# Extra TensorE matmuls early in the attn1 head loop to keep the PE clock up

A Trainium2 kernel in raw Bass, reviewed for correctness before it was run.

## The reference

~~~python
import numpy as np
import jax
import jax.numpy as jnp
def _softmax(x, axis=-1):
    return jax.nn.softmax(x, axis=axis)
def _gelu(x):
    return jax.nn.gelu(x, approximate=True)
def _silu(x):
    return jax.nn.silu(x)
def _sigmoid(x):
    return jax.nn.sigmoid(x)
def _layernorm(x, axis=-1, eps=1e-05):
    m = jnp.mean(x, axis=axis, keepdims=True)
    v = jnp.var(x, axis=axis, keepdims=True)
    return (x - m) / jnp.sqrt(v + eps)
def _scatter_add(tgt, idx, src, axis=0):
    return tgt.at[idx].add(src)
def _segment_sum(src, seg, n):
    return jax.ops.segment_sum(src, seg, n)
kernel_name = 'mk_macaron_d2_jaxref_r8_098385'
def setup_inputs(seed: int=0):
    np.random.seed(seed)
    _w = jnp.asarray
    def _L0_attn_setup():
        import jax, jax.numpy as jnp
        import numpy as np
        import math
        D = 32
        N = 256
        B = 8
        N_PLUS_1 = 256
        key = jax.random.key(seed)
        k1, k2, k3, k4, k5 = jax.random.split(key, 5)
        scale = 1.0 / math.sqrt(D)
        return {'Z_in': jax.random.normal(k1, (B, D + 1, N), dtype=jnp.float32), 'A_l': jax.random.normal(k2, (D, D), dtype=jnp.float32) * scale, 'r_l': jax.random.normal(k3, (1,), dtype=jnp.float32), 'B_l': jax.random.normal(k4, (D, D), dtype=jnp.float32) * scale, 'C_l': jax.random.normal(k5, (D, D), dtype=jnp.float32) * scale}
    _L0_attn_in = _L0_attn_setup()
    def _L0_ffn_setup():
        import jax, jax.numpy as jnp
        import numpy as np
        H = 256
        I = 1024
        MI = 128
        E = 8
        K = 2
        B, S = (2, 128)
        EPS = 1e-06
        ROOT = H ** (-0.5)
        def _rms(x, w=None, eps=EPS):
            ms = jnp.mean(x * x, axis=-1, keepdims=True) + eps
            y = x * jax.lax.rsqrt(ms)
            return y * w if w is not None else y
        def _gelu_tanh(x):
            return jax.nn.gelu(x, approximate=True)
        key = jax.random.key(seed)
        ks = jax.random.split(key, 10)
        s = 0.02
        return {'hidden_states': jax.random.normal(ks[0], (B, S, H), jnp.float32), 'rn_pre1': jnp.ones((H,), jnp.float32), 'rn_pre2': jnp.ones((H,), jnp.float32), 'rn_post1': jnp.ones((H,), jnp.float32), 'rn_post2': jnp.ones((H,), jnp.float32), 'rn_post': jnp.ones((H,), jnp.float32), 'w_gate': jax.random.normal(ks[1], (H, I), jnp.float32) * s, 'w_up': jax.random.normal(ks[2], (H, I), jnp.float32) * s, 'w_down': jax.random.normal(ks[3], (I, H), jnp.float32) * s, 'router_w': jax.random.normal(ks[4], (H, E), jnp.float32) * s, 'router_scale': jnp.ones((H,), jnp.float32), 'per_expert_scale': jnp.ones((E,), jnp.float32), 'we_gate': jax.random.normal(ks[5], (E, H, MI), jnp.float32) * s, 'we_up': jax.random.normal(ks[6], (E, H, MI), jnp.float32) * s, 'we_down': jax.random.normal(ks[7], (E, MI, H), jnp.float32) * s}
    _L0_ffn_in = _L0_ffn_setup()
    def _L1_attn_setup():
        import jax, jax.numpy as jnp
        import numpy as np
        HIDDEN = 256
        HEADS = 16
        HEAD_DIM = HIDDEN // HEADS
        KV_DIM = 128
        SLOPE = 0.0625
        def alibi_bias(seq_len):
            i = jnp.arange(seq_len)[:, None]
            j = jnp.arange(seq_len)[None, :]
            return jnp.where(j <= i, -SLOPE * (i - j).astype(jnp.float32), -jnp.inf)
        key = jax.random.key(seed)
        ks = jax.random.split(key, 6)
        B, S = (2, 256)
        s = 0.02
        return {'hidden_states': jax.random.normal(ks[0], (B, S, HIDDEN), jnp.float32), 'w_dkv': jax.random.normal(ks[1], (KV_DIM, HIDDEN), jnp.float32) * s, 'w_q': jax.random.normal(ks[2], (HIDDEN, HIDDEN), jnp.float32) * s, 'w_uk': jax.random.normal(ks[3], (HIDDEN, KV_DIM), jnp.float32) * s, 'w_uv': jax.random.normal(ks[4], (HIDDEN, KV_DIM), jnp.float32) * s, 'w_o': jax.random.normal(ks[5], (HIDDEN, HIDDEN), jnp.float32) * s}
    _L1_attn_in = _L1_attn_setup()
    def _L1_ffn_setup():
        import jax, jax.numpy as jnp
        import numpy as np
        TOP_K = 4
        key = jax.random.key(seed)
        k1, k2, k3, k4 = jax.random.split(key, 4)
        B, S, D, E, H, O = (4, 256, 256, 8, 128, 256)
        scale = 0.02
        return {'x': jax.random.normal(k1, (B, S, D), dtype=jnp.float32), 'wg': jax.random.normal(k2, (D, E), dtype=jnp.float32) * scale, 'w1': jax.random.normal(k3, (E, H, D), dtype=jnp.float32) * scale, 'w2': jax.random.normal(k4, (E, O, H), dtype=jnp.float32) * scale}
    _L1_ffn_in = _L1_ffn_setup()
    _d = {'L0_attn_Z_in': _L0_attn_in['Z_in'], 'L0_attn_A_l': _L0_attn_in['A_l'], 'L0_attn_r_l': _L0_attn_in['r_l'], 'L0_attn_B_l': _L0_attn_in['B_l'], 'L0_attn_C_l': _L0_attn_in['C_l'], 'L0_ffn_rn_pre1': _L0_ffn_in['rn_pre1'], 'L0_ffn_rn_pre2': _L0_ffn_in['rn_pre2'], 'L0_ffn_rn_post1': _L0_ffn_in['rn_post1'], 'L0_ffn_rn_post2': _L0_ffn_in['rn_post2'], 'L0_ffn_rn_post': _L0_ffn_in['rn_post'], 'L0_ffn_w_gate': _L0_ffn_in['w_gate'], 'L0_ffn_w_up': _L0_ffn_in['w_up'], 'L0_ffn_w_down': _L0_ffn_in['w_down'], 'L0_ffn_router_w': _L0_ffn_in['router_w'], 'L0_ffn_router_scale': _L0_ffn_in['router_scale'], 'L0_ffn_per_expert_scale': _L0_ffn_in['per_expert_scale'], 'L0_ffn_we_gate': _L0_ffn_in['we_gate'], 'L0_ffn_we_up': _L0_ffn_in['we_up'], 'L0_ffn_we_down': _L0_ffn_in['we_down'], 'L1_attn_w_dkv': _L1_attn_in['w_dkv'], 'L1_attn_w_q': _L1_attn_in['w_q'], 'L1_attn_w_uk': _L1_attn_in['w_uk'], 'L1_attn_w_uv': _L1_attn_in['w_uv'], 'L1_attn_w_o': _L1_attn_in['w_o'], 'L1_ffn_wg': _L1_ffn_in['wg'], 'L1_ffn_w1': _L1_ffn_in['w1'], 'L1_ffn_w2': _L1_ffn_in['w2']}
    _x0 = _d['L0_attn_Z_in']
    _d['L0_attn_Z_in'] = jax.random.normal(jax.random.fold_in(jax.random.key(seed), 1), (4, 256, 256), dtype=_x0.dtype)
    del _x0
    return _d
def reference(L0_attn_Z_in, L0_attn_A_l, L0_attn_r_l, L0_attn_B_l, L0_attn_C_l, L0_ffn_rn_pre1, L0_ffn_rn_pre2, L0_ffn_rn_post1, L0_ffn_rn_post2, L0_ffn_rn_post, L0_ffn_w_gate, L0_ffn_w_up, L0_ffn_w_down, L0_ffn_router_w, L0_ffn_router_scale, L0_ffn_per_expert_scale, L0_ffn_we_gate, L0_ffn_we_up, L0_ffn_we_down, L1_attn_w_dkv, L1_attn_w_q, L1_attn_w_uk, L1_attn_w_uv, L1_attn_w_o, L1_ffn_wg, L1_ffn_w1, L1_ffn_w2):
    def _L0_attn_ref(Z_in, A_l, r_l, B_l, C_l):
        import jax, jax.numpy as jnp
        import numpy as np
        import math
        D = 32
        N = 256
        B = 8
        N_PLUS_1 = 256
        X = Z_in[:, :D, :]
        Y = Z_in[:, D:, :]
        U = jnp.einsum('ij,bjn->bin', B_l, X)
        W = jnp.einsum('ij,bjn->bin', C_l, X)
        scores = jnp.einsum('bdn,bdm->bnm', U, W)
        att = jax.nn.relu(scores)
        att = att.at[:, N_PLUS_1 - 1, N_PLUS_1 - 1].set(0.0)
        X_att = jnp.einsum('bdn,bnm->bdm', X, att)
        X_out = X + jnp.einsum('ij,bjm->bim', A_l, X_att)
        Y_out = Y + r_l * jnp.einsum('bdn,bnm->bdm', Y, att)
        return jnp.concatenate([X_out, Y_out], axis=1)
    def _L0_ffn_ref(hidden_states, rn_pre1, rn_pre2, rn_post1, rn_post2, rn_post, w_gate, w_up, w_down, router_w, router_scale, per_expert_scale, we_gate, we_up, we_down):
        import jax, jax.numpy as jnp
        import numpy as np
        H = 256
        I = 1024
        MI = 128
        E = 8
        K = 2
        B, S = (2, 128)
        EPS = 1e-06
        ROOT = H ** (-0.5)
        def _rms(x, w=None, eps=EPS):
            ms = jnp.mean(x * x, axis=-1, keepdims=True) + eps
            y = x * jax.lax.rsqrt(ms)
            return y * w if w is not None else y
        def _gelu_tanh(x):
            return jax.nn.gelu(x, approximate=True)
        b, s, h = hidden_states.shape
        T = b * s
        dense_in = _rms(hidden_states, rn_pre1)
        dense_out = _gelu_tanh(dense_in @ w_gate) * (dense_in @ w_up) @ w_down
        dense_out = _rms(dense_out, rn_post1)
        x = hidden_states.reshape(T, h)
        xr = _rms(x) * router_scale * ROOT
        router_logits = xr @ router_w
        probs = jax.nn.softmax(router_logits, axis=-1)
        top_w, top_i = jax.lax.top_k(probs, K)
        top_w = top_w / jnp.sum(top_w, axis=-1, keepdims=True)
        top_w = top_w * per_expert_scale[top_i]
        aff = jnp.zeros((T, E), x.dtype).at[jnp.arange(T)[:, None], top_i].set(top_w)
        moe_in = _rms(hidden_states, rn_pre2).reshape(T, h)
        g = jnp.einsum('th,ehm->tem', moe_in, we_gate)
        u = jnp.einsum('th,ehm->tem', moe_in, we_up)
        eo = jnp.einsum('tem,emh->teh', _gelu_tanh(g) * u, we_down)
        moe_out = jnp.einsum('te,teh->th', aff, eo).reshape(b, s, h)
        moe_out = _rms(moe_out, rn_post2)
        return _rms(dense_out + moe_out, rn_post)
    def _L1_attn_ref(hidden_states, w_dkv, w_q, w_uk, w_uv, w_o):
        import jax, jax.numpy as jnp
        import numpy as np
        HIDDEN = 256
        HEADS = 16
        HEAD_DIM = HIDDEN // HEADS
        KV_DIM = 128
        SLOPE = 0.0625
        def alibi_bias(seq_len):
            i = jnp.arange(seq_len)[:, None]
            j = jnp.arange(seq_len)[None, :]
            return jnp.where(j <= i, -SLOPE * (i - j).astype(jnp.float32), -jnp.inf)
        B, S, _ = hidden_states.shape
        scale = HEAD_DIM ** (-0.5)
        c_kv = hidden_states @ w_dkv.T
        q = (hidden_states @ w_q.T).reshape(B, S, HEADS, HEAD_DIM)
        k = (c_kv @ w_uk.T).reshape(B, S, HEADS, HEAD_DIM)
        v = (c_kv @ w_uv.T).reshape(B, S, HEADS, HEAD_DIM)
        scores = jnp.einsum('bqhd,bkhd->bhqk', q, k) * scale
        scores = scores + alibi_bias(S)[None, None]
        attn = jax.nn.softmax(scores, axis=-1)
        out = jnp.einsum('bhqk,bkhd->bqhd', attn, v).reshape(B, S, HIDDEN)
        return out @ w_o.T
    def _L1_ffn_ref(x, wg, w1, w2):
        import jax, jax.numpy as jnp
        import numpy as np
        TOP_K = 4
        B, S, D = x.shape
        xt = x.reshape(B * S, D)
        gate = xt @ wg
        top_val, top_idx = jax.lax.top_k(gate, TOP_K)
        gs = jax.nn.softmax(top_val, axis=-1)
        gs_eff = jnp.ones_like(gs) + gs - jax.lax.stop_gradient(gs)
        h = jax.nn.relu(jnp.einsum('nd,ehd->neh', xt, w1))
        out_all = jnp.einsum('neh,eoh->neo', h, w2)
        out_k = jnp.take_along_axis(out_all, top_idx[:, :, None], axis=1)
        out = jnp.einsum('nk,nko->no', gs_eff, out_k)
        return out.reshape(B, S, -1)
    x = L0_attn_Z_in
    x = x + 0.5 * _L0_ffn_ref(_layernorm(x, axis=-1), L0_ffn_rn_pre1, L0_ffn_rn_pre2, L0_ffn_rn_post1, L0_ffn_rn_post2, L0_ffn_rn_post, L0_ffn_w_gate, L0_ffn_w_up, L0_ffn_w_down, L0_ffn_router_w, L0_ffn_router_scale, L0_ffn_per_expert_scale, L0_ffn_we_gate, L0_ffn_we_up, L0_ffn_we_down)
    x = x + _L0_attn_ref(_layernorm(x, axis=-1), L0_attn_A_l, L0_attn_r_l, L0_attn_B_l, L0_attn_C_l)
    x = x + 0.5 * _L0_ffn_ref(_layernorm(x, axis=-1), L0_ffn_rn_pre1, L0_ffn_rn_pre2, L0_ffn_rn_post1, L0_ffn_rn_post2, L0_ffn_rn_post, L0_ffn_w_gate, L0_ffn_w_up, L0_ffn_w_down, L0_ffn_router_w, L0_ffn_router_scale, L0_ffn_per_expert_scale, L0_ffn_we_gate, L0_ffn_we_up, L0_ffn_we_down)
    x = x + 0.5 * _L1_ffn_ref(_layernorm(x, axis=-1), L1_ffn_wg, L1_ffn_w1, L1_ffn_w2)
    x = x + _L1_attn_ref(_layernorm(x, axis=-1), L1_attn_w_dkv, L1_attn_w_q, L1_attn_w_uk, L1_attn_w_uv, L1_attn_w_o)
    x = x + 0.5 * _L1_ffn_ref(_layernorm(x, axis=-1), L1_ffn_wg, L1_ffn_w1, L1_ffn_w2)
    return x
_drawn_inputs = setup_inputs
def setup_inputs(seed=0):
    import zlib
    import numpy as np
    out = dict(_drawn_inputs(seed))
    spreads = {'L0_ffn_rn_pre1': (1.0, 0.2),
     'L0_ffn_rn_pre2': (1.0, 0.2),
     'L0_ffn_rn_post1': (1.0, 0.2),
     'L0_ffn_rn_post2': (1.0, 0.2),
     'L0_ffn_rn_post': (1.0, 0.2),
     'L0_ffn_router_scale': (1.0, 0.2),
     'L0_ffn_per_expert_scale': (1.0, 0.2)}
    factors = {'L1_attn_w_dkv': 8.0,
     'L1_attn_w_q': 8.0,
     'L1_attn_w_uk': 8.0,
     'L1_attn_w_uv': 8.0,
     'L1_attn_w_o': 8.0,
     'L1_ffn_wg': 8.0,
     'L1_ffn_w1': 8.0,
     'L1_ffn_w2': 8.0}
    for name, (base, spread) in spreads.items():
        noise = np.random.default_rng([zlib.crc32(name.encode()), seed]).standard_normal(out[name].shape)
        drawn = base * np.exp(spread * noise) if base else spread * noise
        out[name] = jnp.asarray(drawn.astype(out[name].dtype))
    for name, factor in factors.items():
        out[name] = (out[name] * factor).astype(out[name].dtype)
    return out
~~~

## The kernel before

This version passed the check below.

Parts that the change does not touch are left out, as marked.

~~~python
from collections import namedtuple
from contextlib import ExitStack
import concourse.bass as bass
from concourse import mybir
F32 = mybir.dt.float32
F32R = mybir.dt.float32r
U32 = mybir.dt.uint32
ALU = mybir.AluOpType
ACT = mybir.ActivationFunctionType
AX = mybir.AxisListType
P = 128
D = 256
TOKENS = 1024
TILES = TOKENS // P
BT = 4
BLK = BT * P
KC = D // P
E = 8
J0 = 8
U0 = J0 + E
U1 = E
LN_EPS = 1e-5
RMS_EPS = 1e-6
ROOT = float(D) ** -0.5
SA = 32
HEADS = 16
HD = D // HEADS
SLOT = 32
SEQ = 256
LAG = 2
STAGES = ["ffn0", "attn0", "ffn0", "ffn1", "attn1", "ffn1"]
NORMS = [(0, 0), (0, 1), (1, 0), (2, 0), (1, 1), (2, 1), (3, 0), (3, 1), (4, 0), (4, 1), (5, 0), (5, 1)]
HOSTED = (1, 2)
BY_ACT = 7
WA = 2 * D + 2 * P + D + D + 2 * D
W_Q, W_C, W_K, W_V, W_O = 0, 2 * D, 3 * D, 4 * D, 5 * D
PAIRS = HEADS // 2
PAIR = 2 * HD
K_ROWS = 3 * PAIR
ONE_COL = K_ROWS + 4
GROUP = 4
TURN = 7
SUM = 14
OUT_STEPS = (28, 30, 33, 35, 37, 39)
V_STEPS = (25, 41)
LN_STEPS = (57, 61)
Z_STEP = 66
HALF = PAIRS // 2
SLOTS = 16
STACKED = 16 * 9
HALVES = SLOTS // HALF
Stage = namedtuple("Stage", "s kind p gap k before after d0 d1")
FAR = 3.0e38
NA = 3
N_SETUP = 6
def program(nc, x_in, w0, w1, wr, pre, posts, att0, r0, ident_in, cap_in, iota_in, wa, rows_in, bias_in, split_out, out,
            stages=STAGES):
    with ExitStack() as ctx:
        def sb(name, shape, dt=F32):
            return ctx.enter_context(nc.sbuf_tensor(name, shape, dt))
        def sem(name):
            return ctx.enter_context(nc.semaphore(name))
        ps = ctx.enter_context(nc.psum_tensor("ps", [P, 8, 512], F32))
        x = sb("x", [P, TILES, D])
        z2 = sb("z", [P, 2, BT, D])
        zh = sb("zh", [P, KC, BLK], F32R)
        zl = sb("zl", [P, KC, BLK], F32R)
        w1_h = sb("w1_h", [P, E, 2 * D], F32R)
        w1_l = sb("w1_l", [P, E, 2 * D], F32R)
        NST = 2
        stage = sb("stage", [P, NST, 3 * D])
        stage1 = stage
        wr_raw = sb("wr_raw", [P, 2, KC, E])
        wr_h = sb("wr_h", [P, 2, KC, P], F32R)
        wr_l = sb("wr_l", [P, 2, KC, P], F32R)
        pre_c = sb("pre_c", [P, 3, KC])
        post_b = sb("post_b", [P, 3 * D + E])
        ident = sb("ident", [P, P])
        cap_c = sb("cap_c", [P, 1])
        iota_b = sb("iota_b", [P, BT * E])
        gel = sb("gel", [P, 2, BLK])
        act32 = sb("act32", [P, 2, BLK])
        ah = sb("ah", [P, NA, BLK], F32R)
        al = sb("al", [P, NA, BLK], F32R)
        macc = sb("macc", [P, BT, D])
        comb = sb("comb", [P, BT, D])
        tmp = sb("tmp", [P, BT, D])
        sq = sb("sq", [P, BT, D], mybir.dt.bfloat16)
        bn = sb("bn", [P, BT, 6])
        mv = sb("mv", [P, BT, 2])
        zs = sb("zs", [P, BT])
        mean_n = sb("mean_n", [P, BT])
        shift_z = sb("shift_z", [P, BT])
        zs_e = sb("zs_e", [P, BT])
        half = sb("half", [P, BT])
        ssq = sb("ssq", [P, 3, BT])
        ssq_e = sb("ssq_e", [P, 3, BT])
        rinv = sb("rinv", [P, 3, BT])
        small = sb("small", [SA, BLK])
        lgt = small[0:E, :]
        pxs = small[:, :].rearrange("p (s d) -> p s d", s=2)
        lg = sb("lg", [P, BT, E])
        mx = sb("mx", [P, BT, 8])
        mi = sb("mi", [P, BT, 8], U32)
        mif = sb("mif", [P, BT, 8])
        lsh = sb("lsh", [P, BT, E])
        lex = sb("lex", [P, BT, E])
        eq = sb("eq", [P, BT, E, 4])
        selm = sb("selm", [P, BT, E])
        em = sb("em", [P, BT, E])
        esum = sb("esum", [P, BT])
        erec = sb("erec", [P, BT])
        gs = sb("gs", [P, BT, E])
        gs1 = sb("gs1", [P, BT, E])
        aff = sb("aff", [P, 2, BT, E])
        a0 = sb("a0", [SA, 3 * SA])
        r0c = sb("r0c", [P, 1])
        m0 = sb("m0", [P, 2, P])
        pt = sb("pt", [SA, SA])
        mt = macc[:, :, :].rearrange("p (s c) d -> p s c d", c=2)
        att = comb[:, :, :].rearrange("p (s c) d -> p s c d", c=2)
        with ExitStack() as first:
            def sb0(name, shape, dt=F32R):
                return first.enter_context(nc.sbuf_tensor(name, shape, dt))
            w0u_h = sb0("w0u_h", [P, U0, KC, 2, P])
            w0u_l = sb0("w0u_l", [P, U0, KC, 2, P])
            w0d_h = sb0("w0d_h", [P, U0, D])
            w0d_l = sb0("w0d_l", [P, U0, D])
        wa_h = sb("wa_h", [P, WA], F32R)
        wa_l = sb("wa_l", [P, WA], F32R)
        bias = sb("bias", [P, 3 * P])
        ch = sb("ch", [P, BLK], F32R)
        cl = sb("cl", [P, BLK], F32R)
        qh = sb("qh", [P, 2, BLK], F32R)
        ql = sb("ql", [P, 2, BLK], F32R)
        kh, kl = ah, al
        qs = sb("qs", [P, SLOTS, SEQ], F32R)
        ks = sb("ks", [P, SLOTS, 2, SEQ], F32R)
        va = sb("va", [P, BT, HEADS, SLOT])
        pbt = sb("pbt", [P, 2, 4, 3 * P])
        shift = macc[:, :, :].rearrange("p t d -> p (t d)").rearrange("p (s c m) -> p s c m", s=2, c=4)
        wa_raw = va[:, :, :, :].rearrange("p t h s -> p (t h s)")[:, 0:WA]
        rows_raw = pbt[:, :, :, :].rearrange("p g j q -> p (g j q)")[K_ROWS:P, 0:2 * SEQ]
        ot = [b[:, :, :].rearrange("p s (g q) -> p (s g) q", q=SEQ) for b in (gel, act32)]
        on = comb[:, 0:2, :]
        oth, otl = [[t[:, i, :].rearrange("p (t c q) -> p t c q", t=2, c=KC) for t, i in ((a, 2), (a, 2), (a, 2), (q, 0))]
                    for a, q in ((ah, qh), (al, ql))]
        pad = sb("pad", [P, 2 * SEQ], F32R)
        mark = sb("mark", [P, 1])
        nmin = sb("nmin", [P, 2, 4, 2])
        rec = sb("rec", [P, 2, HEADS])
        x_in_s = [sem(f"x_loaded{b}") for b in range(3)]
        ident_s = sem("ident_loaded")
        pre_s = sem("pre_weights_loaded")
        const_s = sem("consts_loaded")
        stage_s = [sem(f"stage_loaded{i}") for i in range(NST)]
        out_s = sem("out_stored")
        x_half_s = sem("x_first_tiles_done")
        setup_pool = sem("setup_pool")
        wr_split = sem("router_split")
        w_hi = sem("weights_hi")
        w_lo = sem("weights_lo")
        bn_s = sem("ln_stats")
        mv_s = sem("ln_mean_var")
        zse_s = sem("ln_var_eps")
        zs_s = sem("ln_scale")
        mean_n_s = sem("ln_mean_negated")
        shift_z_s = sem("ln_shift")
        z_s = sem("z_ready")
        zt_s = sem("zt_ready")
        zh_s = sem("zh_ready")
        zl_s = sem("zl_ready")
        gu_s = sem("gate_up_ready")
        gelu_s = sem("gelu_ready")
        prod_s = sem("prod_ready")
        ah_s = sem("act_hi_ready")
        al_s = sem("act_lo_ready")
        down_s = sem("down_ready")
        acc_s = sem("moe_accumulated")
        h1_s = sem("hidden1_ready")
        ah1_s = sem("hidden1_hi_ready")
        al1_s = sem("hidden1_lo_ready")
        down1_s = sem("down1_ready")
        lgt_ps_s = sem("logits_t_in_psum")
        lgt_s = sem("logits_t_ready")
        lg_ps_s = sem("logits_in_psum")
        tk = sem("topk_steps")
        lsh_s = sem("logits_shifted")
        lex_s = sem("logits_exp")
        dsq_s = sem("dense_squares")
        msq_s = sem("moe_squares")
        csq_s = sem("sum_squares")
        rms_e_s = sem("rms_eps_added")
        rd_s = sem("dense_rms_ready")
        rm_s = sem("moe_rms_ready")
        rc_s = sem("sum_rms_ready")
        dn_s = sem("dense_normed")
        mn_s = sem("moe_normed")
        comb_s = sem("sum_ready")
        fin_s = sem("ffn_out_ready")
        x_s = [sem(f"x_done{b}") for b in range(2)]
        a0_set = sem("attn0_setup")
        pt_ps_s = sem("attn0_bc_in_psum")
        mt_ps_s = sem("attn0_mt_in_psum")
        px_ps_s = sem("attn0_px_in_psum")
        mt_s = sem("attn0_mt")
        px_s = sem("attn0_px")
        sc_ps_s = sem("attn0_scores_in_psum")
        att_s = sem("attn0_relu")
        attz_s = sem("attn0_corner")
        xz_s = sem("attn0_xz")
        o0_s = sem("attn0_out_in_psum")
        upd_s = sem("attn0_updated")
        wa_s = sem("attn1_weights_loaded")
        sel_in_s = sem("attn1_consts_loaded")
        zero_s = sem("k_stacks_zeroed")
        written_s = [[sem(f"{kind}_written{m}") for m in range(2)] for kind in "qk"]
        rows_s = sem("k_rows_rounded")
        pad_zero_s = sem("zeros_ready")
        pad_s = sem("k_rows_spread")
        stack_s = [sem(f"stacks_loaded{i}") for i in range(HALVES)]
        zth_ps = sem("half_zt_ready")
        zhh_s = sem("half_zh_ready")
        zlh_s = sem("half_zl_ready")
        wah_s = sem("attn1_weights_hi")
        wal_s = sem("attn1_weights_lo")
        q_ps = sem("q_in_psum")
        qh_s = sem("q_hi")
        ql_s = sem("q_lo")
        c_ps = sem("ckv_in_psum")
        ch_s = sem("ckv_hi")
# ... lines 232 to 289 left out
        WL = 4
        TK = 11
        PV_BANK = 5
        MISC_BANK, OUT_BANK = 6, 7
# ... lines 294 to 299 left out
        def v_bank(n):
            return OUT_BANK if n >= 2 else 2 + n
        def head(hd):
            return hd // 2 % SLOTS, hd % 2
# ... lines 304 to 308 left out
        def out_bank(n, t):
            return PV_BANK if t and n == 3 else OUT_BANK
        @block.sync
        def _(sp):
# ... lines 313 to 320 left out
            def write(b, m, kind):
                hi, lo, hi_s, lo_s = ((qh, ql, qh_s, ql_s), (kh, kl, kh_s, kl_s))[kind]
                sp.wait_ge(hi_s, 2 * b + m + 1)
                sp.wait_ge(lo_s, 2 * b + m + 1)
# ... lines 325 to 386 left out
        def _(pool):
# ... lines 388 to 424 left out
            def hidden_lo(st, b):
                for c in range(U1):
# ... lines 427 to 444 left out
                    if st.k + b == 1 and c >= U1 - WL and "attn1" in stages:
                        i = c - (U1 - WL)
                        cols = slice(i * WA // WL, (i + 1) * WA // WL)
                        if i == 0:
                            pool.wait_ge(wah_s, 1)
                        nc.gpsimd.tensor_tensor(wa_l[:, cols], wa_raw[:, cols], wa_h[:, cols].bitcast(F32),
                                                ALU.subtract).then_inc(wal_s, 1)
            def mask(hd):
# ... lines 453 to 485 left out
        def _(pe):
# ... lines 487 to 490 left out
            def transposes(p):
                pe.wait_ge(z_s, p + 1)
                if p == attn1_p + 1:
                    for done in (qh_s, ql_s):
                        pe.wait_ge(done, 2)
                    for done in (kh_s, kl_s):
                        pe.wait_ge(done, 1)
                if p == 0:
                    pe.wait_ge(ident_s, 16)
                for kc in range(KC):
                    for t in range(BT):
                        mm = pe.transpose(ps[:, kc, t * P:(t + 1) * P], z2[:, NORMS[p][1], t, kc * P:(kc + 1) * P],
                                          ident[:, :])
                    mm.then_inc(zt_s, 1)
            def logits_t(which, bank, first):
                if first:
                    pe.wait_ge(wr_split, 1)
                for kc in range(KC):
                    mm = split3(ps[:, bank, :], wr_h[:, which, kc, :], wr_l[:, which, kc, :],
                                zh[:, kc, :], zl[:, kc, :], kc == 0, kc == KC - 1)
                mm.then_inc(lgt_ps_s, 1)
            def logits(bank, n):
                pe.wait_ge(lgt_s, n + 1)
                for t in range(BT):
                    mm = pe.transpose(ps[:, bank, t * E:(t + 1) * E], lgt[:, t * P:(t + 1) * P], ident[0:E, 0:E])
                mm.then_inc(lg_ps_s, 1)
            def left_downs(st, b):
                if before(st, b) == "ffn0":
                    for i in (LAG, 1):
                        down0(units(st, b, "ffn0") - i)
                if before(st, b) == "ffn1":
                    for i in (LAG, 1):
                        down1(units(st, b, "ffn1") - i)
            def block_start(st, b):
                if before(st, b) == "ffn0":
                    pe.wait_ge(prod_s, units(st, b, "ffn0") - 1)
                if before(st, b) == "ffn1":
                    pe.wait_ge(ah1_s, units(st, b, "ffn1"))
                if before(st, b) != "attn1":
                    transposes(norm(st, b))
                left_downs(st, b)
            def split_ready(p):
                pe.wait_ge(zh_s, KC * zt_count(p))
                pe.wait_ge(zl_s, KC * zt_count(p))
            def ffn0(st):
                k = st.k
                for b in range(2):
                    for c in range(U0):
                        n, fb = U0 * (k + b) + c, k + b
                        if c == 0:
                            block_start(st, b)
                            split_ready(norm(st, b))
                        if fb == 0:
                            pe.wait_ge(w_hi, c + 1)
                            pe.wait_ge(w_lo, c + 1)
                        if n >= 2:
                            pe.wait_ge(prod_s, n - 1)
                        for g in range(2):
                            for kc in range(KC):
                                mm = split3(ps[:, 2 * (n % 2) + g, :], w0u_h[:, c, kc, g, :], w0u_l[:, c, kc, g, :],
                                            zh[:, kc, :], zl[:, kc, :], kc == 0, kc == KC - 1)
                        mm.then_inc(gu_s, 1)
                        if c == 1:
                            if fb:
                                pe.wait_ge(acc_s, E * fb - 1)
                            logits_t(0, 6, fb == 0)
                        if fb == 0 and c == 1:
                            pe.wait_ge(const_s, 16 * N_SETUP)
                            pe.matmul(ps[0:SA, 7, 0:SA], a0[:, 2 * SA:3 * SA], a0[:, SA:2 * SA], start=True, stop=True)\
                              .then_inc(pt_ps_s, 1)
                        if c == 3:
                            logits(6, routed["ffn0", fb])
                        a = hosted(fb)
                        if a is not None and c == 9:
                            attn0_out(a, 1)
                        if c >= LAG:
                            down0(n - LAG)
                        if a is not None and c == 6:
                            attn0_mt(a, 0)
                            attn0_px(a)
                        if a is not None and c == 7:
                            attn0_mt(a, 1)
                            attn0_scores(a, 0)
                        if a is not None and c == 8:
                            attn0_scores(a, 1)
                            attn0_out(a, 0)
            def down0(n):
                fb, c = divmod(n, U0)
                pe.wait_ge(ah_s, n + 1)
                pe.wait_ge(al_s, n + 1)
                if c == 0 and fb:
                    pe.wait_ge(acc_s, E * fb)
                if c == J0 and fb == 0 and "attn0" in stages:
                    pe.wait_ge(a0_set, 3)
                if c == J0:
                    pe.wait_ge(tk, TK * routed["ffn0", fb] + 1)
                    if hosted(fb) is not None:
                        pe.wait_ge(x_s[hosted(fb)], 2)
                if c == J0 + 1:
                    pe.wait_ge(dn_s, fb + 1)
                if c >= J0 + 2:
                    pe.wait_ge(acc_s, E * fb + c - J0 - 1)
                base = 4 if c < J0 or (c - J0) % 2 else 6
                for t in range(BT):
                    o = ps[:, base + t // 2, (t % 2) * D:(t % 2 + 1) * D]
                    start = (c == 0 and t % 2 == 0) if c < J0 else True
                    mm = split3(o, ah[:, n % NA, t * P:(t + 1) * P], al[:, n % NA, t * P:(t + 1) * P],
                                w0d_h[:, c, :], w0d_l[:, c, :], start, c >= J0 - 1, skip_group_check=c < J0)
                mm.then_inc(down_s, 1)
            def ffn1(st):
                k = st.k
                for b in range(2):
                    for c in range(U1):
                        n, fb = U1 * (k + b) + c, k + b
                        last_out = before(st, b) == "attn1"
                        if c == 0:
                            block_start(st, b)
                            if last_out:
                                out_back(3, 0)
                                out_back(3, 1)
                            split_ready(norm(st, b))
                            if before(st, b) == "ffn0":
                                pe.wait_ge(prod_s, U0 * f0)
                            if fb:
                                pe.wait_ge(tk, TK * routed["ffn1", fb - 1] + 1)
                            logits_t(1, 3, not f0)
                            if last_out:
                                out_turn(3, 0)
                                out_turn(3, 1)
                        if c == 1 and last_out:
                            out_project(3, 0)
                            out_project(3, 1)
                        if fb == 0:
                            pe.wait_ge(w_hi, U0 + c + 1)
                            pe.wait_ge(w_lo, U0 + c + 1)
                        if n >= 3:
                            pe.wait_ge(ah1_s, n - 2)
                        for kc in range(KC):
                            mm = split3(ps[:, n % 3, :], w1_h[:, c, kc * P:(kc + 1) * P], w1_l[:, c, kc * P:(kc + 1) * P],
                                        zh[:, kc, :], zl[:, kc, :], kc == 0, kc == KC - 1)
                        mm.then_inc(h1_s, 1)
                        if c == 1:
                            logits(3, routed["ffn1", fb])
                        if c >= LAG:
                            down1(n - LAG)
            def down1(n):
                c, slot = n % U1, (U0 * f0 + n) % NA
                pe.wait_ge(al1_s, n + 1)
                if f0 or n >= 2:
                    pe.wait_ge(acc_s, E * f0 + n - 1)
                if "attn1" in stages and n == U1 * 2:
                    pe.wait_ge(yt_s, 8)
                for t in range(BT):
                    mm = split3(ps[:, 6 - 2 * (n % 2) + t // 2, (t % 2) * D:(t % 2 + 1) * D],
                                ah[:, slot, t * P:(t + 1) * P], al[:, slot, t * P:(t + 1) * P],
                                w1_h[:, c, D:], w1_l[:, c, D:], True, True)
                mm.then_inc(down1_s, 1)
            def attn1(st):
                p = st.p
                block_start(st, 0)
                pe.wait_ge(wal_s, WL)
                split_ready(p)
                project_c(0)
                project_q(0, 0)
                project_q(0, 1)
                project_k(0, 0)
                pe.wait_ge(acc_s, E * f0 + U1 * st.d1 - 1)
                project_k(0, 1)
                transposes(p + 1)
                project_v(0)
                project_v(1)
                split_ready(p + 1)
                project_c(1)
                project_q(1, 0)
                for s in range(4 * HEADS + SUM):
                    if s < 4 * HEADS:
                        scores(s)
                    if s == 1:
                        project_k(1, 0)
                    if s == 3:
                        project_q(1, 1)
                    if s == 5:
                        project_k(1, 1)
                    if TURN <= s < 4 * HEADS + TURN:
                        scores_t(s - TURN)
                    if s % GROUP == 1 and GROUP < s < 4 * HEADS + GROUP:
                        shift_turn(s // GROUP - 1)
                    if s >= SUM and (s - SUM) % GROUP == 0:
                        for c in range(2):
                            pv((s - SUM) // GROUP, c)
                    for n in range(3):
                        if s - HEADS * n in OUT_STEPS:
                            i = OUT_STEPS.index(s - HEADS * n)
                            (out_back, out_turn, out_project)[i % 3](n, i // 3)
                    if s in V_STEPS:
                        project_v(2 + V_STEPS.index(s))
                    if s == Z_STEP and st.after:
                        pe.wait_ge(sm_s, 4 * HEADS)
                        transposes(p + 2)
                if st.after != "ffn1":
                    for step in (out_back, out_turn, out_project):
                        step(3, 0)
                        step(3, 1)
            def project_q(b, m):
                if b and m == 0:
                    pe.wait_ge(v_s, 2)
                for kc in range(KC):
                    w = W_Q + kc * D + m * P
                    mm = split3(ps[:, q_bank(b, m), :], wa_h[:, w:w + P], wa_l[:, w:w + P], zh[:, kc, :], zl[:, kc, :],
                                kc == 0, kc == KC - 1)
                mm.then_inc(q_ps, 1)
            def project_c(b):
                if b:
                    pe.wait_ge(v_s, 1)
                for kc in range(KC):
                    w = W_C + kc * P
                    mm = split3(ps[:, c_bank(b), :], wa_h[:, w:w + P], wa_l[:, w:w + P], zh[:, kc, :], zl[:, kc, :],
                                kc == 0, kc == KC - 1)
                mm.then_inc(c_ps, 1)
            def project_k(b, m):
                pe.wait_ge(ch_s, b + 1)
                pe.wait_ge(cl_s, b + 1)
                if b and m == 0:
                    pe.wait_ge(kh_s, 2)
                    pe.wait_ge(kl_s, 2)
                w = W_K + m * P
                split3(ps[:, k_bank(b, m), :], wa_h[:, w:w + P], wa_l[:, w:w + P], ch[:, :], cl[:, :], True, True)\
                    .then_inc(k_ps, 1)
            def project_v(n):
                if n == 1:
                    pe.wait_ge(qh_s, 1)
                    pe.wait_ge(ql_s, 1)
                elif n == 2:
                    pe.wait_ge(qh_s, 4)
                    pe.wait_ge(ql_s, 4)
                elif n == 3:
                    pe.wait_ge(yt_s, 2)
                for i in range(2):
                    t = 2 * (n % 2) + i
                    mm = split3(ps[:, v_bank(n), i * D:(i + 1) * D], ch[:, t * P:(t + 1) * P],
                                cl[:, t * P:(t + 1) * P], wa_h[:, W_V:W_V + D], wa_l[:, W_V:W_V + D], True, True)
                mm.then_inc(v_ps, 1)
            def scores(hd):
                gp, e = divmod(hd, 2)
                slot, k_both = gp % SLOTS, ks[0:K_ROWS, gp % SLOTS, :, :]
                both, *second = pair_scores(gp)
                if e == 0:
                    if gp % HALF == 0:
                        h = gp // HALF
                        pe.wait_ge(stack_s[h % HALVES], STACKED * (h // HALVES + 1))
                    if gp == 0:
                        for done in (kh_s, kl_s):
                            pe.wait_ge(done, 2)
                    if gp >= 2:
                        pe.wait_ge(sm_s, 2 * gp - 3)
                    pe.matmul(both, qs[0:K_ROWS, slot, 0:P], k_both[:, :, 0:P], start=True, stop=True)
                elif gp:
                    pe.wait_ge(sm_s, 2 * gp)
                pe.matmul(second[e], qs[0:K_ROWS, slot, P:SEQ], k_both[:, e, :], start=True, stop=True).then_inc(s_ps, 1)
            def shift_turn(g):
                if g == 0:
                    pe.wait_ge(shz_s, 2)
                    pe.wait_ge(ch_s, 2)
                    pe.wait_ge(cl_s, 2)
                    pe.wait_ge(acc_s, E * f0 + U1 * blocks_before_attn1)
                pe.wait_ge(shl_s, g + 1)
                if g:
                    pe.wait_ge(sht_s, g)
                for i in range(4):
                    mm = pe.transpose(ps[:, 2, i * P:(i + 1) * P], shift[:, g % 2, i, :], ident[:, :])
                mm.then_inc(sht_ps, 1)
            def scores_t(hd):
                slot, e = head(hd)
                bank = turned_bank(hd)
                if hd == 0:
                    pe.wait_ge(pad_s, 16)
                    pe.wait_ge(qh_s, 3)
                    pe.wait_ge(ql_s, 3)
                if hd == 1:
                    pe.wait_ge(kh_s, 3)
                    pe.wait_ge(kl_s, 3)
                pe.wait_ge(sht_s, hd // GROUP + 1)
                if hd >= 2:
                    pe.wait_ge(exp_s, hd - 1)
                pe.matmul(ps[:, bank, 0:P], ks[:, slot, e, P:SEQ], qs[:, slot, P:SEQ],
                          start=True, stop=True)
                pe.matmul(ps[:, bank, P:3 * P], ks[:, slot, e, 0:P], qs[:, slot, :],
                          start=True, stop=True).then_inc(t_ps, 1)
            def pv(g, c):
                n, gi = divmod(g, 4)
                if c == 0:
                    pe.wait_ge(cap_s, GROUP * (g + 1))
                    if g == 0:
                        pe.wait_ge(kh_s, 4)
                        pe.wait_ge(kl_s, 4)
                    if gi == 0:
                        pe.wait_ge(v_s, n + 1)
                    if g:
                        pe.wait_ge(ot_s, g)
                for j in range(4):
                    o = ps[SLOT * j:SLOT * (j + 1), PV_BANK, g % 2 * SEQ + c * P:(g % 2 + 1) * SEQ]
                    mm = pe.matmul(o, va[:, 2 * (n % 2) + c, 4 * gi + j, :],
                                   pbt[:, g % 2, j, P * (1 - c):P * (3 - 2 * c)], start=c == 0, stop=c == 1,
                                   skip_group_check=True, tile_position=(0, SLOT * j))
                if c == 1:
                    mm.then_inc(pv_ps, 1)
            def out_back(n, t):
                pe.wait_ge(ot_s, 4 * (n + 1))
                if t == 0 and n < 2:
                    pe.wait_ge(v_s, 3 + n)
                if n == 3:
                    pe.wait_ge(yt_s, 2 * n)
                elif 2 * n + t:
                    pe.wait_ge(yt_s, 2 * n + t)
                for g in range(4):
                    mm = pe.transpose(ps[:, out_bank(n, t), g * P:(g + 1) * P], ot[n % 2][:, g, t * P:(t + 1) * P],
                                      ident[:, :])
                mm.then_inc(ob_ps, 1)
            def out_turn(n, t):
                pe.wait_ge(on_s, 2 * n + t + 1)
                for kc in range(KC):
                    mm = pe.transpose(ps[:, out_bank(n, t), kc * P:(kc + 1) * P], on[:, t, kc * P:(kc + 1) * P],
                                      ident[:, :])
                mm.then_inc(o2_ps, 1)
            def out_project(n, t):
                pe.wait_ge(oth_s, 2 * n + t + 1)
                pe.wait_ge(otl_s, 2 * n + t + 1)
                for kc in range(KC):
                    w = W_O + kc * D
                    mm = split3(ps[:, out_bank(n, t), 0:D], oth[n][:, t, kc, :], otl[n][:, t, kc, :],
                                wa_h[:, w:w + D], wa_l[:, w:w + D], kc == 0, kc == KC - 1)
                mm.then_inc(y_ps, 1)
            def attn0_mt(a, i):
                z = z2[:, a, :, :]
                if i == 0:
                    pe.wait_ge(z_s, NORMS.index((1, a)) + 1)
                    pe.wait_ge(a0_set, 3)
                else:
                    pe.wait_ge(mt_s, 2 * a + 1)
                for c in range(2):
                    for t in range(2):
                        mm = pe.matmul(ps[:, 7, c * D + t * P:c * D + (t + 1) * P],
                                       z[:, 2 * i + t, c * P:(c + 1) * P], m0[:, t, :], start=True, stop=True)
                mm.then_inc(mt_ps_s, 1)
            def attn0_px(a):
                pe.wait_ge(tk, TK * routed["ffn0", HOSTED[a]] + 1)
                for i in range(2):
                    mm = pe.matmul(ps[0:SA, 6, i * D:(i + 1) * D], pt[:, :], z2[0:SA, a, 2 * i, :], start=True, stop=True)
                mm.then_inc(px_ps_s, 1)
            def attn0_scores(a, i):
                pe.wait_ge(px_s, a + 1)
                if i:
                    pe.wait_ge(mt_s, 2 * a + 2)
                for c in range(2):
                    mm = pe.matmul(ps[:, 6 + i, c * D:(c + 1) * D], z2[0:SA, a, 2 * i, c * P:(c + 1) * P],
                                   pxs[:, i, :], start=True, stop=True)
                mm.then_inc(sc_ps_s, 1)
            def attn0_out(a, i):
                pe.wait_ge(mt_s, 2 * a + i + 1)
                pe.wait_ge(att_s, 2 * a + i + 1)
                pe.wait_ge(attz_s, 2 * a + i + 1)
                for dt in range(2):
                    for c in range(2):
                        mm = pe.matmul(ps[:, 6 + i, dt * D:(dt + 1) * D], mt[:, i, c, dt * P:(dt + 1) * P],
# ... lines 855 to 861 left out
        def _(act):
# ... lines 863 to 882 left out
            def z_hi(p):
                for kc in range(KC):
                    act.wait_ge(zt_s, KC * (zt_count(p) - 1) + kc + 1)
                    nc.scalar.activation(zh[:, kc, :], ps[:, kc, :], ACT.Copy).then_inc(zh_s, 1)
            def squares(i, src, wait, before, done):
                act.wait_ge(*wait)
# ... lines 889 to 952 left out
            def ffn1(st):
                p, k = st.p, st.k
                for b in range(2):
                    for c in range(U1):
# ... lines 957 to 984 left out
                        if fb == 1 and c == 2 and "attn1" in stages:
                            act.wait_ge(wa_s, 16)
                            nc.scalar.activation(wa_h[:, :], wa_raw, ACT.Copy).then_inc(wah_s, 1)
                        if fb == 1 and c == 4 and "attn1" in stages:
                            act.wait_ge(sel_in_s, 32)
                            nc.scalar.activation(pad[K_ROWS:P, :], rows_raw, ACT.Copy).then_inc(rows_s, 1)
            def q_hi(b, m):
                act.wait_ge(q_ps, 2 * b + m + 1)
                if b:
                    act.wait_ge(written_s[0][m], 32)
                nc.scalar.activation(qh[:, m, :], ps[:, q_bank(b, m), :], ACT.Copy, scale=-(HD ** -0.5)).then_inc(qh_s, 1)
            def c_hi(b):
                act.wait_ge(c_ps, b + 1)
# ... lines 998 to 1089 left out
        def _(dve):
            steps = {"tk": 0}
            step = sem("setup_dve")
            V = nc.vector
# ... lines 1094 to 1150 left out
            def z_lo(p):
                for kc in range(KC):
                    dve.wait_ge(zh_s, KC * (zt_count(p) - 1) + kc + 1)
                    V.tensor_tensor(zl[:, kc, :], ps[:, kc, :], zh[:, kc, :].bitcast(F32), ALU.subtract).then_inc(zl_s, 1)
            def tstep(i):
                i.then_inc(tk, 1)
# ... lines 1157 to 1408 left out
            def q_lo(b, m):
                dve.wait_ge(qh_s, 2 * b + m + 1)
                if b:
                    dve.wait_ge(written_s[0][m], 32)
                V.scalar_tensor_tensor(ql[:, m, :], ps[:, q_bank(b, m), :], -(HD ** -0.5), qh[:, m, :].bitcast(F32),
                                       ALU.mult, ALU.subtract).then_inc(ql_s, 1)
            def c_lo(b):
                dve.wait_ge(ch_s, b + 1)
# ... lines 1417 to 1549 left out
def kernel(**inputs):
# ... lines 1551 to 1579 left out
    arrays = {
        "x": a["L0_attn_Z_in"].reshape(TOKENS, D), "w0": w0, "w1": w1, "wr": wr, "pre": pre, "posts": posts,
        "att0": att0, "r0": a["L0_attn_r_l"], "ident": np.eye(P, dtype=np.float32), "cap": cap,
        "iota": np.tile(np.arange(E, dtype=np.float32), BT), "wa": wa,
# ... lines 1584 to 1587 left out
    args = [nc.dram_tensor(f"in_{k}_dram", v.shape, mybir.dt.from_np(v.dtype), kind="ExternalInput").ap()
            for k, v in arrays.items()]
    out = nc.dram_tensor("out_dram", (TOKENS, D), F32, kind="ExternalOutput").ap()
    split_out = nc.dram_tensor("split_out", (2, 2, 2, D, BLK), F32, kind="Internal").ap()
# ... lines 1592 to 1595 left out
~~~

## The change

The first steps of the attn1 head loop leave TensorE mostly waiting on other engines, so its clock gate may fall back to half rate. The change issues two full-width matmuls per step for `s` from 6 to 11, reading the resident `wa_h` and `zh` and writing `OUT_BANK`, whose contents nobody will use. `OUT_BANK` is needed for real work only later, from `project_v(2)` at step 25. Waits on `qh_s` and `ql_s` stand in front, so that the bank is taken only after earlier projections have been evacuated.

~~~diff
--- before.py
+++ after.py
@@ -44,8 +44,9 @@
 OUT_STEPS = (28, 30, 33, 35, 37, 39)
 V_STEPS = (25, 41)
 LN_STEPS = (57, 61)
 Z_STEP = 66
+WARM_STEPS = (6, 12)
 HALF = PAIRS // 2
 SLOTS = 16
 STACKED = 16 * 9
 HALVES = SLOTS // HALF
@@ -670,8 +671,13 @@
                     if s == 3:
                         project_q(1, 1)
                     if s == 5:
                         project_k(1, 1)
+                    if WARM_STEPS[0] <= s < WARM_STEPS[1]:
+                        pe.wait_ge(qh_s, 3)
+                        pe.wait_ge(ql_s, 3)
+                        for kc in range(KC):
+                            pe.matmul(ps[:, OUT_BANK, :], wa_h[:, 0:P], zh[:, kc, :], start=True, stop=True)
                     if TURN <= s < 4 * HEADS + TURN:
                         scores_t(s - TURN)
                     if s % GROUP == 1 and GROUP < s < 4 * HEADS + GROUP:
                         shift_turn(s // GROUP - 1)
~~~

## The check

The check is the build for the chip, then a run in the instruction-level simulator with its race detector on. The run must end, and the outputs must be finite and agree with the reference within bounds. The ways it can end:

A. it passes
B. a data race: two accesses to the same memory (SBUF, PSUM or DRAM) that nothing orders, a PSUM bank conflict among them
C. a semaphore race: a wait that different increments can meet, or an increment or clear that is not ordered with a wait and can change what the wait sees
D. deadlock or hang: instructions wait on each other for ever, whether the build finds the cycle, the simulator stops, or the run times out
E. NaN or inf turns up in an output or on the way
F. wrong values: finite, but they differ from the reference by more than the check allows
G. a read of memory that was never written or still holds another tile's data, or an access out of bounds
H. the build refuses the kernel: no space, an operand or instruction that the hardware rules do not allow, or a check of the builder such as low-precision accumulation
I. the chip stops the program with an error

## The review, before the run

**PSUM bank 7, the main risk.** The new code writes `ps[:, OUT_BANK, :]`, all 128 partitions and all 512 columns of bank 7, twelve times. The question is who still reads bank 7 at step 6. The definitions of `q_bank`, `c_bank` and `k_bank` are left out, so they must be inferred from the existing waits.

- `project_v(0)` writes bank 2 and `project_v(1)` bank 3, by `return OUT_BANK if n >= 2 else 2 + n`.
- `project_c(1)` waits for `v_s` 1, which fits bank 2. `project_q(1, 0)` waits for `v_s` 2, which fits bank 3.
- `scores_t(0)` waits for `qh_s` 3 and `ql_s` 3, so its `turned_bank` is the bank of q(1,0). That also fits bank 3.
- `project_v(2)` writes bank 7 and waits for `qh_s` 4 and `ql_s` 4. Its operands `ch`, `cl`, `wa_h` and `wa_l` do not need that wait. The remaining reason is that q(1,1) sits in bank 7.
- `project_q(1, 1)` needs no wait of its own. The even `down1` units use banks 6 and 7, and the `acc_s` wait before `project_k(0, 1)` already frees them. This fits bank 7 as well.

**Counts.** `q_hi(b, m)` waits for `q_ps` at `2 * b + m + 1`, and each call increments `qh_s` once. Value 3 therefore means q(1,0) has been copied, and value 4 means q(1,1). The new block waits for 3 on both semaphores. `project_q(1, 1)` is issued at step 3, and at step 6 the new matmul overwrites the same bank. ScalarE's `q_hi(1, 1)` and VectorE's `q_lo(1, 1)` may still have to read it. PE program order covers write after write, but not these two reads.

**Could another wait close it?** Before the matmuls of step 6, `scores(5)` has waited for `sm_s` 4 and `shift_turn(0)` for `shl_s` 1. These order the bank only if the producing engine runs `q_lo(1, 1)` before those increments. `q_lo(1, 1)` itself waits for `qh_s` 4, so it would cover both reads. The code is hidden. A VectorE order that takes `q_lo(1, 1)` after the step for head 3 leaves `sm_s` 4 saying nothing. `shl_s` helps only if VectorE produces it after `q_lo(1, 1)`. This is the main route to a pass.

If the order is missing, the write races two readers. The Trainium skill's PSUM page says TensorE writing a bank and quadrant that another engine reads is a collision, not something the chip arbitrates. Values of `qh` and `ql` for block 1 could also be wrong, but the race detector should speak first.

**Checked and found safe.**
- `zh` is complete by `split_ready(p + 1)`. It is next rewritten after `transposes(p + 2)` at step 66, which follows on PE and signals `zt_s`.
- `wa_h` is loaded and rounded before attn1: `wal_s` is produced after `wah_s`, and it is not rewritten in the code shown.
- Shapes: a 128x128 stationary and a 128x512 moving operand, both F32R, give 512 fp32, exactly one bank.
- Each matmul has `start=True, stop=True`, so no accumulation group stays open. The later `project_v(2)` starts its own.
- No semaphore is incremented, so no later count shifts.
- Deadlock: `scores_t(0)` at step 7 already made the same waits. q(1,0) is projected before the loop, so waiting one step earlier should not close a cycle.
- Nothing downstream reads the discarded values. `project_v(2)` and `out_back` overwrite bank 7 later in PE order.

**Least trusted place:** `pe.wait_ge(qh_s, 3)` and `pe.wait_ge(ql_s, 3)` in front of a write to `OUT_BANK`, where `project_v(2)` asks for 4 on the same bank.

Chances: A 20%, B 71%, C 1%, D 2%, E 1%, F 3%, G 1%, H 1%, I 0%.

Forecast: B.

## The result

The version failed with a data race.

~~~text
PsumBankConflict: PSUM bank conflict (core 0): PE WRITE(ps) and the earlier Activation READ(ps) both use PSUM bank 7, partitions 0-31, and nothing orders them: the earlier instruction is Activation instruction #333 and engine PE is only synchronized with Activation instructions through #332. Two engines may not access one 2048-byte PSUM bank within the same 32-partition quadrant at the same time, reads included and whether or not their bytes overlap (here partitions 0-127 on Activation and 0-127 on PE): the bank is one single-ported RAM per partition and the hardware does not arbitrate. On trn2 the NEFF runs to completion and NRT reports TRAINIUM_NC_ERROR_TYPE_PSUM_COLLISION (NRT_EXEC_COMPLETED_WITH_ERR, code 1004), a colliding read can return corrupted data and a colliding Activation or DVE write is mostly dropped; measured for every pairing of a PE write, an Activation read or write and a DVE read or write in one block, clean across quadrants and across banks. Order the two with a semaphore wait, or put them on different banks. (neuron-cc's scheduler fences such pairs, in a pass concourse does not run; Tile serializes the accesses to each PSUM bank.)
Prior Instruction I-5082 : ACT Activation wait:S[q_written1]>=32 out=[dt.float32r@qh_set+512:[[1024, 128], [1, 512]]] in=[dt.float32@ps_set+3584:[[4096, 128], [1, 512]], 0, -0.25, 0] func=ActivationFunctionType.Copy  update:S[q_hi]++1
Current Instruction I-3123 :  PE Matmult wait:S[q_lo]>=3 out=[dt.float32@ps_set+3584:[[4096, 128], [1, 512]]] in=[dt.float32r@zh_set:[[1024, 128], [1, 512]], dt.float32r@wa_h_set:[[1792, 128], [1, 128]]] start_tensor_calc=True stop_tensor_calc=True tile_size=(128, 128) tile_position=(0, 0) 
~~~

## The repair

A later version passed the same check. Against the failing version:

~~~diff
--- before.py
+++ after.py
@@ -667,20 +667,20 @@
                     if s < 4 * HEADS:
                         scores(s)
                     if s == 1:
                         project_k(1, 0)
                     if s == 3:
                         project_q(1, 1)
                     if s == 5:
                         project_k(1, 1)
                     if WARM_STEPS[0] <= s < WARM_STEPS[1]:
-                        pe.wait_ge(qh_s, 3)
-                        pe.wait_ge(ql_s, 3)
+                        pe.wait_ge(qh_s, 4)
+                        pe.wait_ge(ql_s, 4)
                         for kc in range(KC):
                             pe.matmul(ps[:, OUT_BANK, :], wa_h[:, 0:P], zh[:, kc, :], start=True, stop=True)
                     if TURN <= s < 4 * HEADS + TURN:
                         scores_t(s - TURN)
                     if s % GROUP == 1 and GROUP < s < 4 * HEADS + GROUP:
                         shift_turn(s // GROUP - 1)
                     if s >= SUM and (s - SUM) % GROUP == 0:
                         for c in range(2):
                             pv((s - SUM) // GROUP, c)
~~~

## Why

**The fault.** Block 1's second query projection sits in PSUM bank 7, and the new matmuls overwrite that bank after a wait that covers only the projection before it.

The message identifies both sides.

- The earlier instruction is an Activation reading `ps_set+3584`. One bank is 512 fp32 and 7 × 512 = 3584, so it reads bank 7.
- Its output is `qh_set+512`, the second row of `qh`, so m = 1. Its wait is `S[q_written1]>=32`, which `q_hi` makes only under `if b:`, so b = 1. Its scale of -0.25 equals `-(HD ** -0.5)` for HD = 16. This is `q_hi(1, 1)`.
- The later instruction is a Matmult on `zh_set` and `wa_h_set` at offset 0, writing `ps_set+3584` and waiting for `S[q_lo]>=3`. It is a kc = 0 matmul of the added block. The message does not say which of the six steps it belongs to.

**The count.** `q_hi(b, m)` waits for `q_ps` at `2 * b + m + 1` and adds one to `qh_s`. `q_lo(b, m)` waits for `qh_s` at the same number and adds one to `ql_s`. The value 3 is reached after (1, 0), and (1, 1) brings 4. PE issues `project_q(1, 1)` at step 3, and from step 6 the new block may run with both semaphores at 3. PE order keeps the two PE writes apart, but it says nothing about when ScalarE and VectorE have read the first one.

The other PE waits do not help. `scores(5)` waits for `sm_s` 4 and `shift_turn(0)` for `shl_s` 1, but the tool finds PE "only synchronized with Activation instructions through #332", while the read is #333. `q_lo(1, 1)` waits for `qh_s` 4, so an order through `q_lo(1, 1)` would have brought #333 with it. It follows that the VectorE read of bank 7 was not ordered either; the tool reported only the ScalarE one.

The kernel already has the right numbers for this bank. `project_v(2)` takes `v_bank(2)`, which is `OUT_BANK`, and waits for `qh_s` 4 and `ql_s` 4. The waits for 3 match those of `scores_t(0)`.

**The repair.** It changes both waits from 3 to 4. Now `q_hi(1, 1)` and `q_lo(1, 1)` have both read bank 7 before the first new matmul writes it. This is a real cure: the missing order now exists, and the check passed. `pe.wait_ge(ql_s, 4)` does the work, since `q_lo(1, 1)` itself waits for `qh_s` 4. The `qh_s` wait states the ScalarE half openly. Raising `qh_s` alone would leave the VectorE read unordered (not run).

The wait creates no cycle: `project_q(1, 1)` precedes it on PE, and the repaired version ran to the end.

The operands and the `start`/`stop` flags have nothing to do with the fault. `WARM_STEPS`, the place in the loop and the choice of bank are what make the new matmuls meet q(1,1), and the message names a different bank as another way out; the repair keeps them all and adds the missing order instead.

**Not settled.** No run shows whether the matmuls keep the PE clock up, or what the longer wait costs PE at step 6. No run shows values computed with the race lost: in the failing run the read was the earlier access, and the tool objected to the missing order.

## On a chip

Yes, if the two accesses meet in time: the Trainium skill's page on PSUM says the hardware does not arbitrate a TensorE write against a ScalarE or VectorE access to the same bank and quadrant, that the run ends with error 1004, and that colliding reads mostly return wrong data. If the matmul finished first, the code shows that `q_hi(1, 1)` and `q_lo(1, 1)` would split the throwaway product instead of the query projection. How often either would happen on a chip was not run.

## The review in hindsight

The review found the fault and forecast the right letter. The deciding step was to compare two waits on one bank: `project_v(2)` also writes bank 7 and asks for `qh_s` 4 and `ql_s` 4, although its own operands do not need them. From this the review concluded that q(1,1) sits in bank 7, without seeing `q_bank`, and the message's offset 3584 confirms it. The review then counted that 3 means (1, 0) and 4 means (1, 1).

It also looked for an accidental order through `sm_s` 4 and `shl_s` 1 and said on what that would depend. It left the question open because the VectorE order is hidden, and the tool closed it: nothing PE had waited for reached the ScalarE read. There is no real flaw in the argument.

## What to carry to other kernels

When a change writes scratch results to a PSUM bank, treat the write as a new owner: find every earlier real result in that bank that may still be unread (different columns can hold different ones), list every engine that reads one, and check that the wait covers the count that each of those reads produces. Look at how existing code that takes the same bank waits; a different number in the new code must be explained. That the results are thrown away does not help, because the overwrite can still hit a reader of the bank's earlier contents.
